# A change to a kernel

A Trainium2 kernel in raw Bass. Each change is traced through the code before it is run; then its result is given, and at the end why.

## The inputs

From the reference program:

~~~python
kernel_name = 'mk_hybrid_d1_jaxref_r8_4eb415'
~~~

The reference program's inputs, by name, type and shape:

~~~text
L0_attn_a_x: float32 [8, 256, 128]
L0_attn_a_gamma: float32 [128]
L0_attn_a_Wq: float32 [128, 1024]
L0_attn_a_Wkv: float32 [128, 128]
L0_attn_a_q_scale: float32 [64]
L0_attn_a_k_scale: float32 [64]
L0_attn_a_null_kv: float32 [2, 2, 64]
L0_attn_a_Wout: float32 [1024, 128]
L0_attn_b_Wq: float32 [128, 128]
L0_attn_b_bq: float32 [128]
L0_attn_b_Wk: float32 [128, 128]
L0_attn_b_bk: float32 [128]
L0_attn_b_Wv: float32 [128, 128]
L0_attn_b_bv: float32 [128]
L0_ffn_gate_w: float32 [8, 128]
L0_ffn_expert_bias: float32 [8]
L0_ffn_w_up: float32 [8, 176, 128]
L0_ffn_w_down: float32 [8, 128, 176]
L0_ffn_shared_w_up: float32 [176, 128]
L0_ffn_shared_w_down: float32 [128, 176]
~~~

## The kernel

This version passes the check below. Parts that the changes do not touch are left out, as marked.

~~~python
from contextlib import ExitStack
import concourse.bass as bass
from concourse import mybir
P = 128
SEQS, SEQ, DIM = 8, 256, 128
TILES = SEQ // P
HEADS, DH = 16, 64
PAIRS = HEADS // 2
NULLS = 2
PREFIX = 64
EXPERTS, HID = 8, 176
REST = HID - P
# ... lines 13 to 18 left out
TAIL = SEQ - KEYS0 - P
# ... lines 20 to 29 left out
SMALL = [("ident", P), ("nullpad", P), ("dsel", PAIRS // 2 * 32), ("ssel", 64), ("bv", P),
         ("qs_row", DH), ("ks_row", DH), ("ebias", TILES * EXPERTS), ("iota", TILES * EXPERTS),
         ("qs", 1), ("ks", 1), ("gamma", 1), ("bq", 1), ("bk", 1)]
# ... lines 33 to 49 left out
    def count(self, per, k):
        if isinstance(self.value, int):
            return max(0, per * self.value + k)
        if (per, k) not in self.held:
            self.held[per, k] = self.eng.snap(self.value * per + k)
        return self.held[per, k]
def hybrid_layer(nc, x_in, small_in, split_in, half_in, wq_in, wout_in, sdn_in, bsel_in, out, phases="AFBG"):
    ctx = ExitStack()
    with ctx:
# ... lines 59 to 92 left out
        s_k_lo = sem("k_lo")
# ... lines 94 to 126 left out
        s_q_taken = sem("q_taken")
        s_qk_scale = sem("qk_scale")
        s_qn = sem("qn")
        s_qss = sem("qss")
# ... lines 131 to 136 left out
        s_rn2 = sem("rn2")
        s_rn2T = sem("rn2T")
# ... lines 139 to 141 left out
        s_s0 = sem("s0")
# ... lines 143 to 177 left out
        bsel = sb("bsel", [P, PAIRS, P], F32R)
# ... lines 179 to 195 left out
        ident = sm("ident")
        dsel = sm("dsel").rearrange("p (r m) -> p r m", r=PAIRS // 2)
        ssel = sm("ssel").rearrange("p (u m) -> p u m", u=2)
# ... lines 199 to 213 left out
        qsq = sb("qsq", [P, PAIRS, SEQ])
        qf = sb("qf", [P, PAIRS, SEQ])
        q2 = sb("q2", [P, 2, PAIRS, 2, SEQ], F32R)
        qss_sb = sb("qss_sb", [P, SEQ])
        nw = sb("nw", [P, 4, TILES, HEADS])
        rn2 = sb("rn2", [P, TILES, P], F32R)
        rn2T = sb("rn2T", [P, SEQ], F32R)
# ... lines 221 to 245 left out
        qT = qsq[:, 0:2, :]
        kT = qsq[:, 2:4, :]
        vb = qsq[:, 4:6, :].rearrange("p a (t d) -> p a t d", t=TILES)
# ... lines 249 to 256 left out
        S1, O, DEN, M0, M1, FIN = banks[2:8]
# ... lines 258 to 299 left out
        def _(pool):
            nc.gpsimd.memset(nT_hi[:].bitcast(F32), 0.0).then_inc(s_zeros, 1)
            nc.gpsimd.memset(nT_lo[:].bitcast(F32), 0.0).then_inc(s_zeros, 1)
            nc.gpsimd.memset(rn2[:].bitcast(F32), 0.0).then_inc(s_zeros, 1)
# ... lines 304 to 309 left out
            def attend(seq, nxt, norm):
                for c in range(PAIRS):
                    buf = c % 4
                    pool.wait_ge(s_exp0, seq.count(PAIRS, c + 1))
                    alone(pool, seq)
                    for lo, n, base, step in ((0, PREFIX, PREFIX + NULLS - 1, 0), (PREFIX, KEYS0 - PREFIX, PREFIX + NULLS, 1)):
                        part = p0[:, buf, :, lo:lo + n]
                        last = nc.gpsimd.affine_select(out=part, in_=part, compare_op=ALU.is_ge, fill=0.0, base=base,
                                                       pattern=[[0, 2], [step, n]], channel_multiplier=-1)
                    last.then_inc(s_masked0, 1)
                    pool.wait_ge(s_exp1, seq.count(PAIRS, c + 1))
                    alone(pool, seq)
                    if c == ENDS:
                        nc.gpsimd.affine_select(out=p2[:], in_=p2[:], compare_op=ALU.is_ge, fill=0.0, base=0,
                                                     pattern=[[0, PAIRS], [0, 2], [1, TAIL]], channel_multiplier=-1).then_inc(s_masked2, 1)
                    part = p1[:, buf, :, 0:P]
                    nc.gpsimd.affine_select(out=part, in_=part, compare_op=ALU.is_ge, fill=0.0, base=0,
# ... lines 327 to 335 stand in the diff
            pool_rstd(pool, first, 2, 2, LN_EPS)
            pool_rstd(pool, first.step(1), 2, 1, LN_EPS)
            k_norm(first)
            pool_rstd(pool, first.step(1), 2, 2, LN_EPS)
            attend(first, True, True)
            with pool.Fori(0, 2) as i:
                for h in range(2):
                    attend(Seq(pool, i * 2 + (1 + h), (1 + h) % 2), True, True)
            attend(Seq(pool, 5, 1), True, True)
            attend(Seq(pool, 6, 0), True, False)
            attend(Seq(pool, 7, 1), False, False)
            def experts_phase(n):
                def norm(seq):
                    pool_rstd(pool, seq, 1, (2 + 2 * n) * SEQS + 1, LN_EPS)
# ... lines 350 to 360 left out
                def body(s, prev, ahead):
                    shared_square(s)
                    if ahead >= 3:
                        norm(s.step(3))
# ... lines 365 to 367 left out
                for d in range(3):
                    norm(first.step(d))
# ... lines 370 to 383 left out
        def _(dve):
            tt = nc.vector.tensor_tensor
            ts = nc.vector.tensor_scalar
            def norm_stats(src, seq, per, k):
                dve.wait_ge(s_ln_stats, seq.count(per, k - 1))
                for t in range(TILES):
                    last = nc.vector.bn_stats(stats[:, t, :], src(t))
# ... lines 391 to 396 left out
            def norm_apply(src, dst, seq, per, k):
                dve.wait_ge(s_ln_rstd, seq.count(per, k))
                for t in range(TILES):
                    last = ts(dst(t), src(t), mv[:, seq.parity, t, 0:1], rstd[:, seq.parity, t:t + 1], ALU.subtract, ALU.mult)
# ... lines 401 to 409 left out
            def norm1(seq):
                norm_stats(x_in_a(seq), seq, 2, 1)
            def norm2(seq):
                dve.wait_ge(s_nT_psum, seq.count(1, -1))
                norm_apply(x_in_a(seq), half_norm(seq, 0), seq, 2, 1)
                dve.wait_ge(s_normed, seq.count(2, 1))
                norm_stats(half_norm(seq, 0), seq, 2, 2)
            def norm3(seq):
                norm_apply(half_norm(seq, 0), half_norm(seq, 1), seq, 2, 2)
            norm1(s0)
            norm2(s0)
            norm3(s0)
# ... lines 422 to 424 left out
            tt(qk_scale[:], sm("qs"), sm("ks"), ALU.mult).then_inc(dve_prep, 1)
# ... lines 426 to 439 left out
            nc.vector.tensor_copy(bsel[:], bsel_w[:]).then_inc(s_bsel_ready, 1)
            dve.wait_ge(s_load_x[1], 16)
            norm1(s0.step(1))
            dve.wait_ge(s_zeros, 4)
            dve.wait_ge(s_qk_scale, 1)
            def nT_low(seq):
                dve.wait_ge(s_nT_hi, seq.count(1, 1))
                dve.wait_ge(s_q_psum, seq.count(4, 0))
                lo = nT_lo[:, NULLS:].rearrange("p (k w) -> p k w", w=GAP)[:, :, 0:SEQ]
                hi = nT_hi[:, NULLS:].bitcast(F32).rearrange("p (k w) -> p k w", w=GAP)[:, :, 0:SEQ]
                tt(lo, M0[:].rearrange("p (k w) -> p k w", k=2), hi, ALU.subtract).then_inc(s_nT_lo, 1)
            def kv_take(seq):
                par = seq.parity
                dve.wait_ge(s_kv_psum, seq.count(1, 1))
                dve.wait_ge(s_summed, seq.count(4, -4))
                nc.vector.tensor_copy(kv[:, par, 1:, :], M1[:, P:3 * P].rearrange("p (a b) -> p a b", a=2))
                tt(kv[:, par, 0, :], M1[:, 0:P], sm("nullpad"), ALU.add).then_inc(s_kv_chain, 1)
                dve.wait_ge(s_kv_chain, seq.count(3, 1))
                k = kv[:, par, :, 0:DH]
                tt(ksq[:], k, k, ALU.mult).then_inc(s_kv_chain, 1)
                dve.wait_ge(s_kv_chain, seq.count(3, 2))
                nc.vector.tensor_reduce(kss[:], ksq[:], AX.X, ALU.add).then_inc(s_kv_chain, 1)
                dve.wait_ge(s_kv_chain, seq.count(3, 3))
                ts(kss[:], kss[:], 1e-24, None, ALU.max).then_inc(s_kss, 1)
            def k_scale(seq):
                dve.wait_ge(s_krn, seq.count(1, 1))
                dve.wait_ge(s_kT_psum, seq.count(1, 0))
                k = kv[:, seq.parity, :, 0:DH].unsqueeze(2).to_broadcast([P, BLOCKS, 2, DH])
                r = krn[:].unsqueeze(2).unsqueeze(3).to_broadcast([P, BLOCKS, 2, DH])
                tt(kn[:].rearrange("p a (b c) -> p a b c", b=2), k, r, ALU.mult).then_inc(s_kn, 1)
            def k_low(seq):
                dve.wait_ge(s_k_hi, seq.count(1, 1))
                par = seq.parity
                tt(k_lo[:, par], M1[:, 0:3 * P].rearrange("p (a b) -> p a b", a=3), k_hi[:, par].bitcast(F32),
# ... lines 474 to 485 stand in the diff
                dve.wait_ge(s_rsqrt_chain, seq.count(13, 1))
                ts(t1.bitcast(I32), s.bitcast(I32), 1, None, ALU.logical_shift_right).then_inc(s_rsqrt_chain, 1)
                dve.wait_ge(s_rsqrt_chain, seq.count(13, 2))
                ts(y.bitcast(I32), t1.bitcast(I32), -1.0, float(0x5F3759DF), ALU.mult, ALU.add).then_inc(s_rsqrt_chain, 1)
                dve.wait_ge(s_rsqrt_chain, seq.count(13, 3))
                for step in range(3):
                    nc.vector.scalar_tensor_tensor(t1, y, -0.5, y, op0=ALU.mult, op1=ALU.mult).then_inc(s_rsqrt_chain, 1)
                    dve.wait_ge(s_rsqrt_chain, seq.count(13, 4 + 3 * step))
                    tt(t1, t1, s, ALU.mult).then_inc(s_rsqrt_chain, 1)
                    dve.wait_ge(s_rsqrt_chain, seq.count(13, 5 + 3 * step))
                    nc.vector.scalar_tensor_tensor(y, t1, 1.5, y, op0=ALU.add, op1=ALU.mult).then_inc(s_rsqrt_chain, 1)
                    dve.wait_ge(s_rsqrt_chain, seq.count(13, 6 + 3 * step))
                nc.vector.tensor_copy(rn2[:, :, 0:HEADS], y).then_inc(s_rsqrt_chain, 1)
# ... lines 499 to 505 stand in the diff
            def q_low(seq, k):
                dve.wait_ge(s_q_hi, seq.count(4, k + 1))
                par, c = seq.parity, slice(2 * k, 2 * k + 2)
                for h in range(2):
                    own, other = slice(DH * h, DH * h + DH), slice(DH - DH * h, 2 * DH - DH * h)
                    last = tt(q2[other, par, c, h, :], qf[own, c, :], q2[own, par, c, h, :].bitcast(F32), ALU.subtract)
                last.then_inc(s_q_lo, 1)
            def den_take(seq):
                dve.wait_ge(s_summed, seq.count(4, 4))
                nc.vector.tensor_copy(den_sb[:], DEN[:, 0:SEQ])
                dve.wait_ge(s_o_sb, seq.count(4, 4))
                o = o_sb[:, seq.parity, :, SEQ - TAIL:SEQ]
                tail = DEN[:, SEQ:SEQ + PAIRS * TAIL].rearrange("p (a b) -> p a b", a=PAIRS)
                tt(o, o, tail, ALU.add).then_inc(s_den_sb, 1)
            def den_invert(seq):
                dve.wait_ge(s_denT_psum, seq.count(1, 1))
                for t in range(TILES):
                    got = FIN[:, t * P:(t + 1) * P].rearrange("p (b h r) -> p b h r", b=2, h=2)[:, :, :, 0:PAIRS // 2]
                    last = nc.vector.reciprocal(rd[:, t].rearrange("p (h r b) -> p b h r", h=2, b=2), got)
                last.then_inc(s_den_chain, 1)
                dve.wait_ge(s_den_chain, seq.count(2, 1))
                nc.vector.tensor_copy(rd2[:, :, 0:HEADS], rd[:]).then_inc(s_den_chain, 1)
                dve.wait_ge(s_den_chain, seq.count(2, 2))
                tt(rd2[:, :, DH:DH + HEADS], rd[:], rd2[:, :, 0:HEADS].bitcast(F32), ALU.subtract).then_inc(s_rd2, 1)
            def o_norm(seq, k):
                dve.wait_ge(s_o_bc, seq.count(4, k + 1))
                o = o_sb[:, seq.parity, 2 * k:2 * k + 2, :]
                tt(o, o, FIN[:].rearrange("p (a b) -> p a b", a=2), ALU.mult).then_inc(s_on, 1)
# ... lines 534 to 591 stand in the diff
            attend(s0, False, True, True)
            with dve.Fori(0, 2) as i:
                for h in range(2):
                    attend(Seq(dve, i * 2 + (1 + h), (1 + h) % 2), True, True, True)
            attend(Seq(dve, 5, 1), True, True, True)
            attend(Seq(dve, 6, 0), True, True, False)
            attend(Seq(dve, 7, 1), True, False, False)
            last = Seq(dve, 7, 1)
            den_take(last)
            den_invert(last)
            for k in range(4):
                o_norm(last, k)
            add_y(last)
            def experts_phase(n):
# ... lines 606 to 614 left out
                def low(seq):
                    s = shifted(seq, n * 2 * SEQS)
                    dve.wait_ge(s_tT_hi, s.count(1, 1))
                    tt(tT_lo[:, seq.parity], M0[:, 0:SEQ], tT_hi[:, seq.parity].bitcast(F32), ALU.subtract).then_inc(s_tT_lo, 1)
# ... lines 619 to 655 left out
                def body(s, prev, ahead):
# ... lines 657 to 664 left out
                    if prev:
# ... lines 666 to 683 left out
            def causal_phase():
                def shifted(seq, by):
                    return Seq(dve, seq.value + by, seq.parity)
                def x_norm(seq):
                    l = shifted(seq, 2 * SEQS)
                    src = lambda t: x_tile(seq, t)
                    norm_stats(src, l, 1, 1 + SEQS)
                    norm_apply(src, lambda t: normed[:, seq.parity, t, :], l, 1, 1 + SEQS)
                def low(seq):
                    s = shifted(seq, SEQS)
                    dve.wait_ge(s_tT_hi, s.count(1, 1))
                    tt(tT_lo[:, seq.parity], M0[:, 0:SEQ], tT_hi[:, seq.parity].bitcast(F32), ALU.subtract).then_inc(s_tT_lo, 1)
                def kv_bias(seq):
                    par = seq.parity
                    dve.wait_ge(s_b_qk, seq.count(1, 1))
                    ts(kT[:, par], M1[:, 0:SEQ], sm("bk"), None, ALU.add).then_inc(s_b_kT, 1)
# ... lines 700 to 719 left out
                def body(s, prev, ahead):
# ... lines 721 to 736 left out
                dve.wait_ge(s_x_done, SEQS)
                experts_phase(0)
            if "B" in phases:
                dve.wait_ge(s_x_done, 2 * SEQS)
                causal_phase()
            if "G" in phases:
                dve.wait_ge(s_x_done, 3 * SEQS)
                experts_phase(1)
        @block.scalar
        def _(act):
            activate = nc.scalar.activation
            def nT_high(seq):
                act.wait_ge(s_nT_psum, seq.count(1, 1))
                act.wait_ge(s_q_psum, seq.count(4, 0))
# ... lines 751 to 757 stand in the diff
                if k == 0:
                    act.wait_ge(s_qss_psum, seq.count(1, 0))
                    act.wait_ge(s_q_lo, seq.count(4, 0))
                activate(qsq[:, pair, :], q, ACT.Square)
                activate(qf[:, pair, :], q, ACT.Copy, scale=qk_scale[:, 0:1]).then_inc(s_q_taken, 1)
            def k_high(seq):
                act.wait_ge(s_kT_psum, seq.count(1, 1))
                act.wait_ge(s_attended, seq.count(PAIRS, -PAIRS))
                nc.scalar.copy(k_hi[:, seq.parity], M1[:, 0:3 * P].rearrange("p (a b) -> p a b", a=3)).then_inc(s_k_hi, 1)
# ... lines 767 to 773 stand in the diff
                for h in range(2):
                    own = slice(DH * h, DH * h + DH)
                    last = nc.scalar.copy(q2[own, par, c, h, :], qf[own, c, :])
                last.then_inc(s_q_hi, 1)
            def rd_take(seq):
                act.wait_ge(s_rd2T_psum, seq.count(1, 1))
                nc.scalar.copy(rd2T[:], FIN[:, SEQ:2 * SEQ]).then_inc(s_rd2T, 1)
            def y_take(seq):
                act.wait_ge(s_yT_psum, seq.count(1, 1))
                nc.scalar.copy(yT_sb[:], FIN[:, 0:SEQ]).then_inc(s_yT, 1)
            def o_take(seq, k):
                act.wait_ge(s_attended, seq.count(PAIRS, 2 * k + 2))
                nc.scalar.copy(o_sb[:, seq.parity, 2 * k:2 * k + 2, :], O[:].rearrange("p (a b) -> p a b", a=2)).then_inc(s_o_sb, 1)
            def attend(seq, prev, nxt):
                n, p = seq.step(1), seq.step(-1)
                for c in range(PAIRS):
                    buf = c % 4
                    act.wait_ge(s_s0, seq.count(PAIRS, c + 1))
                    act.wait_ge(s_summed, seq.count(4, c // 2 - 1))
# ... lines 793 to 804 stand in the diff
                        if c == 1:
                            q_take(n, 0)
                        if c == 2:
# ... lines 808 to 838 stand in the diff
            with act.Fori(0, 2) as i:
                for h in range(2):
                    attend(Seq(act, i * 2 + (1 + h), (1 + h) % 2), True, True)
            attend(Seq(act, 5, 1), True, True)
# ... lines 843 to 848 stand in the diff
                off = n * SEQS
                def shifted(seq, by):
                    return Seq(act, seq.value + by, seq.parity)
                def high(seq):
                    s = shifted(seq, n * 2 * SEQS)
                    act.wait_ge(s_tT_psum, s.count(1, 1))
                    act.wait_ge(s_up, shifted(seq, off).count(7, -13))
                    nc.scalar.copy(tT_hi[:, seq.parity], M0[:, 0:SEQ]).then_inc(s_tT_hi, 1)
                def tanh(seq):
                    s = shifted(seq, off)
                    act.wait_ge(s_logits, s.count(1, 1))
                    act.wait_ge(s_gate_w, s.count(1, 0))
                    activate(th[:], M0[:, SEQ:SEQ + TILES * EXPERTS].rearrange("p (t e) -> p t e", t=TILES), ACT.Tanh,
                                  scale=0.5).then_inc(s_tanh, 1)
                def xsT_take(seq, k):
# ... lines 864 to 867 left out
                    nc.scalar.copy(xsT[:, seq.parity, 4 * k:4 * k + 4, :],
                                   (M1, DEN)[k][:].bitcast(BF16).rearrange("p (e q) -> p e q", e=4)).then_inc(s_xsT, 1)
                def relus(seq, us):
                    s = shifted(seq, off)
                    for u in us:
                        act.wait_ge(s_up, s.count(7, u + 1))
                        src = (S0[0], S0[1], S1, O)[u % 4][:].rearrange("p (a b) -> p a b", a=2)
                        if u:
                            act.wait_ge(s_hq, s.count(6, u - 6))
                            activate(hr[:, 2 * u - 2:2 * u, :], src, ACT.Relu).then_inc(s_relu, 1)
                        else:
                            act.wait_ge(s_sq_shared, s.count(1, 0))
                            activate(sr[:], src, ACT.Relu).then_inc(s_relu, 1)
                def y_take(seq):
                    act.wait_ge(s_down, shifted(seq, off).count(1, 1))
                    nc.scalar.copy(yT_sb[:], FIN[:, 0:SEQ]).then_inc(s_yT, 1)
                def body(s, prev, ahead):
# ... lines 885 to 892 left out
                    if prev:
# ... lines 894 to 904 left out
            def causal_phase():
                def high(seq):
# ... lines 907 to 909 left out
                    nc.scalar.copy(tT_hi[:, seq.parity], M0[:, 0:SEQ]).then_inc(s_tT_hi, 1)
# ... lines 911 to 921 left out
                def probT_take(seq):
                    act.wait_ge(s_b_pT, seq.count(1, 1))
                    act.wait_ge(s_b_z, seq.count(1, 0))
                    nc.scalar.copy(probT[:], DEN[:, 0:3 * P]).then_inc(s_b_probT, 1)
                def body(s, prev, ahead):
# ... lines 927 to 938 left out
                over_sequences(act, body)
            if "F" in phases:
                experts_phase(0)
            if "B" in phases:
                causal_phase()
            if "G" in phases:
                experts_phase(1)
        @block.tensor
        def _(pe):
            def mm(out_, lhsT, rhs, start=True, stop=True):
                return nc.tensor.matmul(out_, lhsT, rhs, start=start, stop=stop, skip_group_check=True)
            def mm3(out_, l_hi, l_lo, r_hi, r_lo, start=True, stop=True):
                mm(out_, l_lo, r_hi, start, False)
                mm(out_, l_hi, r_lo, False, False)
# ... lines 953 to 977 stand in the diff
                    last = mm3(dst[:, j * SEQ:(j + 1) * SEQ], wq_hi[:, c], wq_lo[:, c], nT_hi[:, rows], nT_lo[:, rows])
# ... lines 979 to 1011 stand in the diff
                pe.wait_ge(s_q_lo, seq.count(4, c // 2 + 1))
                mm(S0[c % 2][:], k_lo[:, par, 0, :], q2[:, par, c], True, False)
                mm(S0[c % 2][:], k_hi[:, par, 0, :], q2[:, par, c], False, True).then_inc(s_s0, 1)
            def sims1(seq, c):
                par = seq.parity
                if c:
                    pe.wait_ge(s_exp1, seq.count(PAIRS, c))
                late = q2[:, par, c, :, SEQ - Q1:]
                mm(S1[:, 0:2 * Q1], k_lo[:, par, 1, :], late, True, False)
                last = mm(S1[:, 0:2 * Q1], k_hi[:, par, 1, :], late, False, True)
                if c == ENDS:
                    ends = q2[:, par].rearrange("p c h q -> p (c h) q")[:, :, SEQ - TAIL:]
                    dst = S1[:, 320:320 + HEADS * TAIL]
                    mm(dst, k_lo[:, par, 2, :], ends, True, False)
                    last = mm(dst, k_hi[:, par, 2, :], ends, False, True)
                last.then_inc(s_s1, 1)
            def weigh_pair(seq, c):
# ... lines 1029 to 1033 left out
                for h in range(2):
                    mm(O[DH * h:DH * h + DH, at:at + SEQ], v[:, 0, :], p0[:, c % 4, h, :], True, False)
                pe.wait_ge(s_masked1, seq.count(PAIRS, c + 1))
                for h in range(2):
                    last = mm(O[DH * h:DH * h + DH, at + SEQ - Q1:at + SEQ], v[:, 1, :], p1[:, c % 4, h, :], False, True)
                last.then_inc(s_attended, 1)
            def sum_pairs(seq, r):
# ... lines 1041 to 1044 left out
                for b, h, rows in four:
                    mm(DEN[rows, 0:SEQ], dsel[:, r, :], p0[:, (2 * r + b) % 4, h, :], r == 0, False)
                for b, h, rows in four:
                    last = mm(DEN[rows, SEQ - Q1:SEQ], dsel[:, r, :], p1[:, (2 * r + b) % 4, h, :], False, False)
                if r == PAIRS // 2 - 1:
                    pe.wait_ge(s_masked2, seq.count(1, 1))
                    for row in range(PAIRS // 2):
                        for b, h, rows in four:
                            mm(DEN[rows, SEQ - TAIL:SEQ], dsel[:, row, :], p2[:, 2 * row + b, h, :], False, row == r)
                    for h in range(2):
                        last = mm(DEN[DH * h:DH * h + DH, SEQ:SEQ + PAIRS * TAIL], v[:, 2, :], p2[:, :, h, :])
                last.then_inc(s_summed, 1)
            def transpose_den(seq):
                pe.wait_ge(s_den_sb, seq.count(1, 1))
                for t in range(TILES):
                    last = nc.tensor.transpose(FIN[:, t * P:(t + 1) * P], den_sb[:, t * P:(t + 1) * P], ident)
                last.then_inc(s_denT_psum, 1)
            def transpose_rd(seq):
                pe.wait_ge(s_rd2, seq.count(1, 1))
                for t in range(TILES):
                    last = nc.tensor.transpose(FIN[:, SEQ + t * P:SEQ + (t + 1) * P], rd2[:, t, :].bitcast(F32), ident)
                last.then_inc(s_rd2T_psum, 1)
            def spread_rd(seq, k):
# ... lines 1068 to 1071 left out
                for j in range(2):
                    last = mm(FIN[:, j * SEQ:(j + 1) * SEQ], bsel[:, 2 * k + j, :], rd2T[:])
                last.then_inc(s_o_bc, 1)
            def project_out(seq):
                pe.wait_ge(s_on, seq.count(4, 4))
                for c in range(PAIRS):
                    last = mm(FIN[:, 0:SEQ], wout[:, c, :], o_sb[:, seq.parity, c, :], c == 0, c == PAIRS - 1)
                last.then_inc(s_yT_psum, 1)
            def transpose_y(seq):
                pe.wait_ge(s_yT, seq.count(1, 1))
                for t in range(TILES):
                    last = nc.tensor.transpose(FIN[:, SEQ + t * P:SEQ + (t + 1) * P], yT_sb[:, t * P:(t + 1) * P], ident)
                last.then_inc(s_y_psum, 1)
            def attend(seq, prev, nxt):
                n, p = seq.step(1), seq.step(-1)
                sims0(seq, 0)
                sims1(seq, 0)
                for c in range(PAIRS):
                    if c + 1 < PAIRS:
                        sims0(seq, c + 1)
                    if nxt:
                        if c == 0:
                            transpose_norms(n)
                        if c == 1:
                            project_kv(n)
                            project_q(n, 0)
                        if c == 2:
# ... lines 1099 to 1115 stand in the diff
                        if c == 2:
                            transpose_rd(p)
                        if 3 <= c <= 6:
                            spread_rd(p, c - 3)
                        if c == 7:
                            project_out(p)
                    if c + 1 < PAIRS:
                        sims1(seq, c + 1)
# ... lines 1124 to 1132 stand in the diff
            pe.wait_ge(s_load_small, 16)
            transpose_norms(s0)
            pe.wait_ge(s_split_parts, 1)
            project_kv(s0)
# ... lines 1137 to 1146 stand in the diff
                spread_rn(s0, k)
            attend(s0, False, True)
            pe.wait_ge(s_load_wout, 16)
            with pe.Fori(0, 2) as i:
                for h in range(2):
                    attend(Seq(pe, i * 2 + (1 + h), (1 + h) % 2), True, True)
            attend(Seq(pe, 5, 1), True, True)
            attend(Seq(pe, 6, 0), True, True)
            attend(Seq(pe, 7, 1), True, False)
            last = Seq(pe, 7, 1)
            transpose_den(last)
            transpose_rd(last)
            for k in range(4):
                spread_rd(last, k)
            project_out(last)
            transpose_y(last)
            def transpose_norm(seq, signals_before, ln_before):
                s = Seq(pe, seq.value + signals_before, seq.parity)
                pe.wait_ge(s_normed, Seq(pe, seq.value + ln_before, 0).count(1, 1))
                for t in range(TILES):
                    last = nc.tensor.transpose(M0[:, t * P:(t + 1) * P], normed[:, seq.parity, t, :], ident)
                last.then_inc(s_tT_psum, 1)
            def experts_phase(n):
# ... lines 1170 to 1175 left out
                def gate(seq):
                    s = shifted(seq, n * 2 * SEQS)
                    pe.wait_ge(s_tT_lo, s.count(1, 1))
                    for t in range(TILES):
                        cols = slice(t * P, (t + 1) * P)
                        last = mm3(M0[:, SEQ + t * EXPERTS:SEQ + (t + 1) * EXPERTS], tT_hi[:, seq.parity, cols],
                                   tT_lo[:, seq.parity, cols], hi_of("gate"), lo_of("gate"))
                    last.then_inc(s_logits, 1)
                def transpose_xs(seq, t):
# ... lines 1185 to 1188 left out
                    for k, dst in ((0, M1), (1, DEN)):
                        d = dst[:].bitcast(BF16).rearrange("p (e q) -> p e q", e=4)
# ... lines 1191 to 1199 left out
                def up(seq, us):
                    s = shifted(seq, off)
                    par = seq.parity
                    for u in us:
                        dst = (S0[0], S0[1], S1, O)[u % 4]
# ... lines 1205 to 1207 left out
                        for j in range(2):
                            cols = slice(j * SEQ, (j + 1) * SEQ)
                            if 1 <= u <= 4:
                                e = 2 * u - 2 + j
                                last = mm(dst[:, cols], wup[:, e, :], xsT[:, par, e, :])
                            elif u:
                                for h in range(2):
                                    e = 4 * (u - 5) + 2 * j + h
                                    last = mm(dst[DH * h:DH * h + DH, cols], wup_rest[:, e, :], xsT[:, par, e, :])
                            else:
                                last = mm3(dst[:, cols], sup_hi[:, j, :], sup_lo[:, j, :], tT_hi[:, par], tT_lo[:, par])
                        last.then_inc(s_up, 1)
                def down(seq):
# ... lines 1221 to 1224 left out
                    for u in range(12):
                        mm(FIN[:, 0:SEQ], wdn[:, u, :], hq[:, seq.parity, u, :], u == 0, False)
                    for j in range(2):
                        last = mm(FIN[:, 0:SEQ], sdn[:, j, :], sq2[:, seq.parity, j, :], False, j == 1)
# ... lines 1229 to 1231 left out
                def body(s, prev, ahead):
# ... lines 1233 to 1242 left out
                    if prev:
                        down(s.step(-1))
                    up(s, range(4, 6))
                    if prev:
# ... lines 1247 to 1261 left out
            def causal_phase():
# ... lines 1263 to 1265 left out
                def project(seq):
# ... lines 1267 to 1270 left out
                    for dst, w in ((S0[0], "wqb"), (M1, "wkb")):
                        last = mm3(dst[:, 0:SEQ], hi_of(w), lo_of(w), tT_hi[:, par], tT_lo[:, par])
# ... lines 1273 to 1278 left out
                def scores(seq):
# ... lines 1280 to 1283 left out
                    mm(O[:, 0:P], hf("identb"), hf("maskb"), True, False)
                    mm(O[:, 0:P], qT[:, par, 0:P], kT[:, par, 0:P], False, True)
                    mm(O[:, P:3 * P], qT[:, par, P:], kT[:, par, :], True, False)
                    mm(O[:, 2 * P:3 * P], hf("identb"), hf("maskb"), False, True).then_inc(s_b_s, 1)
                def attend_causal(seq):
# ... lines 1289 to 1291 left out
                    for k in range(3):
                        last = nc.tensor.transpose(DEN[:, k * P:(k + 1) * P], prob[:, par, k * P:(k + 1) * P], ident)
                    last.then_inc(s_b_pT, 1)
                def weigh(seq):
# ... lines 1296 to 1299 left out
                    mm(FIN[:, 0:P], probT[:, 0:P], vb[:, par, 0, :])
                    mm(FIN[:, P:2 * P], probT[:, P:2 * P], vb[:, par, 0, :], True, False)
                    mm(FIN[:, P:2 * P], probT[:, 2 * P:], vb[:, par, 1, :], False, True).then_inc(s_b_z, 1)
                def body(s, prev, ahead):
# ... lines 1304 to 1323 left out
def pack(inputs):
# ... lines 1325 to 1340 left out
    bsel = np.zeros((P, PAIRS, P), np.float32)
    ssel = np.zeros((P, 2, 32), np.float32)
    for c in range(PAIRS):
        for h in range(2):
            for base in (0, DH):
                bsel[base + h * PAIRS + c, c, DH * h:DH * h + DH] = 1
    for u in range(2):
        for h in range(2):
            ssel[DH * h:DH * h + DH, u, 2 * u + h] = 1
    qs, ks = arr("L0_attn_a_q_scale"), arr("L0_attn_a_k_scale")
    small = {
        "ident": np.eye(P, dtype=np.float32),
        "nullpad": rows_to(np.concatenate([nullkv[0], nullkv[1]], axis=1), P),
        "dsel": dsel.reshape(P, -1), "ssel": ssel.reshape(P, -1),
        "bv": row(arr("L0_attn_b_bv")), "qs_row": row(qs), "ks_row": row(ks),
        "ebias": np.tile(row(arr("L0_ffn_expert_bias")), (1, TILES)),
        "iota": np.tile(row(np.arange(EXPERTS, dtype=np.float32)), (1, TILES)),
        "qs": column(np.tile(qs, 2)), "ks": column(np.tile(ks, 2)), "gamma": column(arr("L0_attn_a_gamma")),
# ... lines 1359 to 1381 left out
    return {
# ... lines 1383 to 1387 left out
        "bsel": bsel,
    }
def kernel(**inputs):
# ... lines 1391 to 1398 left out
    got = run_bass_kernel_spmd(nc, [{"in_" + n: a for n, a in arrays.items()}], core_ids=[0])
    return np.asarray(got.results[0]["out"]).reshape(SEQS, SEQ, DIM)
~~~

## The check

Each version is built for the chip and then run in the instruction-level simulator with its race detector on. The run must end, and the outputs must be finite and agree with the reference within bounds. A version can fail by a data race, a semaphore race, a deadlock, NaN or inf, wrong values, a read of memory that it has not written, or a refusal by the build. The simulator fills memory that was never written with NaN and refuses most reads of bytes that still belong to an earlier tile. The race detector takes semaphore waits and drains, with what follows from them, as order. Queue order serves between TensorE's matmuls and transposes, except in the row-tile case below; on another engine it does not order a compute instruction's write after an earlier compute instruction's read, whatever the distance. It also counts as data races, when nothing orders them, two engines on one PSUM bank and 32-partition quadrant, reads included; two matmuls from different row tiles of one tiling mode into one bank and quadrant; and two Pool instructions in which different Q7 cores both read or both write the same 16 partitions, the cores being counted from each operand's start partition. A wait on an engine's compute instruction covers its earlier compute instructions. Most reads of SBUF or PSUM bytes last written under another tensor's name are refused, padding included.

## Change 1, to the kernel above

~~~diff
--- before.py
+++ after.py
@@ -327,9 +327,9 @@
                                                  pattern=[[0, 2], [1, P]], channel_multiplier=-1).then_inc(s_masked1, 1)
                     if nxt and c == 1:
                         k_norm(seq.step(1))
-                    if norm and c == 3:
+                    if norm and c == 2:
                         pool_rstd(pool, seq.step(2), 2, 1, LN_EPS)
-                    if norm and c == 5:
+                    if norm and c == 4:
                         pool_rstd(pool, seq.step(2), 2, 2, LN_EPS)
             first = Seq(pool, 0, 0)
             pool_rstd(pool, first, 2, 1, LN_EPS)
@@ -474,12 +474,12 @@
                         ALU.subtract).then_inc(s_k_lo, 1)
             def q_sums(seq):
                 dve.wait_ge(s_qss_psum, seq.count(1, 1))
-                nc.vector.tensor_copy(qss_sb[:], M1[:, 0:SEQ]).then_inc(s_qss, 1)
+                nc.vector.tensor_copy(qss_sb[:], M0[:, 0:SEQ]).then_inc(s_qss, 1)
             def q_rsqrt(seq):
                 s, y, t1 = nw[:, 0], nw[:, 1], nw[:, 2]
                 dve.wait_ge(s_qssT_psum, seq.count(1, 1))
                 for t in range(TILES):
-                    got = M0[:, t * P:(t + 1) * P].rearrange("p (g r) -> p g r", g=4)[:, :, 0:4]
+                    got = M0[:, SEQ + t * P:SEQ + (t + 1) * P].rearrange("p (g r) -> p g r", g=4)[:, :, 0:4]
                     got = got.rearrange("p g (u h) -> p h u g", u=2)
                     last = ts(s[:, t].rearrange("p (h u g) -> p h u g", h=2, u=2), got, 1e-24, None, ALU.max)
                 last.then_inc(s_rsqrt_chain, 1)
@@ -499,7 +499,7 @@
                 dve.wait_ge(s_rsqrt_chain, seq.count(13, 13))
                 tt(rn2[:, :, DH:DH + HEADS], y, rn2[:, :, 0:HEADS].bitcast(F32), ALU.subtract).then_inc(s_rn2, 1)
             def q_norm(seq, k):
-                src = (M0, M1)[k % 2]
+                src = (M1, M0)[k % 2]
                 dve.wait_ge(s_q_bc, seq.count(4, k + 1))
                 q = qf[:, 2 * k:2 * k + 2, :]
                 tt(q, q, src[:].rearrange("p (a b) -> p a b", a=2), ALU.mult).then_inc(s_qn, 1)
@@ -534,58 +534,57 @@
             def add_y(seq):
                 dve.wait_ge(s_y_psum, seq.count(1, 1))
                 tt(x_of(seq), x_of(seq), FIN[:, SEQ:2 * SEQ].rearrange("p (t d) -> p t d", t=TILES), ALU.add).then_inc(s_x_done, 1)
-            def q_finish(seq, ks):
-                for k in ks:
-                    q_norm(seq, k)
-                for k in ks:
-                    q_low(seq, k)
             def attend(seq, prev, nxt, norm):
                 n, p, far = seq.step(1), seq.step(-1), seq.step(2)
                 for c in range(PAIRS):
-                    if c == 0 and prev:
-                        den_take(p)
-                    if c == 0 and nxt:
-                        nT_low(n)
-                    if c == 1 and nxt:
-                        kv_take(n)
-                    if c == 1 and prev:
+                    if c == 0:
+                        if prev:
+                            den_take(p)
+                        q_low(seq, 2)
+                        q_low(seq, 3)
+                    if nxt:
+                        if c == 0:
+                            nT_low(n)
+                        if c == 1:
+                            kv_take(n)
+                        if c == 2:
+                            k_scale(n)
+                        if c == 3:
+                            q_sums(n)
+                        if c == 4:
+                            q_rsqrt(n)
+                            k_low(n)
+                        if c == 6:
+                            q_norm(n, 0)
+                            q_norm(n, 1)
+                        if c == 7:
+                            q_low(n, 0)
+                            q_low(n, 1)
+                            q_norm(n, 2)
+                            q_norm(n, 3)
+                    if prev and c == 1:
                         den_invert(p)
-                    if c == 2 and nxt:
-                        k_scale(n)
-                    if c == 3 and nxt:
-                        k_low(n)
-                    if c == 3 and norm:
-                        norm1(far)
-                    if c == 3 and prev:
-                        o_norm(p, 0)
-                    if c == 4 and nxt:
-                        q_sums(n)
-                    if c == 4 and prev:
-                        o_norm(p, 1)
-                    if c == 5 and nxt:
-                        q_rsqrt(n)
-                    if c == 5 and norm:
-                        norm2(far)
-                    if c == 5 and prev:
-                        o_norm(p, 2)
-                    if c == 6 and prev:
-                        o_norm(p, 3)
-                    if c == 6 and norm:
-                        norm3(far)
-                    if c == 7 and nxt:
-                        q_finish(n, (0, 1))
-                if nxt:
-                    q_finish(n, (2, 3))
+                    if norm:
+                        if c == 2:
+                            norm1(far)
+                        if c == 4:
+                            norm2(far)
+                        if c == 5:
+                            norm3(far)
+                    if prev and 3 <= c <= 6:
+                        o_norm(p, c - 3)
                 if prev:
                     add_y(p)
             nT_low(s0)
             kv_take(s0)
             k_scale(s0)
-            k_low(s0)
             q_sums(s0)
             q_rsqrt(s0)
-            q_finish(s0, (0, 1))
-            q_finish(s0, (2, 3))
+            k_low(s0)
+            for k in range(4):
+                q_norm(s0, k)
+                if k < 2:
+                    q_low(s0, k)
             norm2(s0.step(1))
             norm3(s0.step(1))
             dve.wait_ge(s_load_x[2], 16 * (SEQS - 2))
@@ -751,7 +750,7 @@
                 hi = nT_hi[:, NULLS:].rearrange("p (k w) -> p k w", w=GAP)[:, :, 0:SEQ]
                 nc.scalar.copy(hi, M0[:].rearrange("p (k w) -> p k w", k=2)).then_inc(s_nT_hi, 1)
             def q_take(seq, k):
-                src = (M0, M1, M0, M0)[k]
+                src = (M0, M1)[k % 2]
                 act.wait_ge(s_q_psum, seq.count(4, k + 1))
                 pair = slice(2 * k, 2 * k + 2)
                 q = src[:].rearrange("p (a b) -> p a b", a=2)
@@ -767,7 +766,7 @@
             def rn_take(seq):
                 act.wait_ge(s_rn2T_psum, seq.count(1, 1))
                 act.wait_ge(s_q_bc, seq.count(4, 0))
-                nc.scalar.copy(rn2T[:], M1[:, 0:SEQ]).then_inc(s_rn2T, 1)
+                nc.scalar.copy(rn2T[:], M0[:, 0:SEQ]).then_inc(s_rn2T, 1)
             def q_high(seq, k):
                 act.wait_ge(s_qn, seq.count(4, k + 1))
                 par, c = seq.parity, slice(2 * k, 2 * k + 2)
@@ -793,12 +792,20 @@
                     activate(p0[:, buf], S0[c % 2][:].rearrange("p (h q) -> p h q", h=2), ACT.Exp, bias=shift[:, 0:1]).then_inc(s_exp0, 1)
                     if c in (2, 4, 6):
                         o_take(seq, c // 2 - 1)
+                    if prev and c == 0:
+                        o_take(p, 3)
+                    if nxt and c == 7:
+                        q_high(n, 0)
+                        q_high(n, 1)
                     act.wait_ge(s_s1, seq.count(PAIRS, c + 1))
                     if c == ENDS:
                         activate(p2[:], S1[:, 320:320 + HEADS * TAIL].rearrange("p (c h q) -> p c h q", c=PAIRS, h=2), ACT.Exp,
                                  bias=shift[:, 0:1])
                     activate(p1[:, buf], S1[:, 0:2 * Q1].rearrange("p (h q) -> p h q", h=2), ACT.Exp,
                                   bias=shift[:, 0:1]).then_inc(s_exp1, 1)
+                    if c == 0:
+                        q_high(seq, 2)
+                        q_high(seq, 3)
                     if nxt:
                         if c == 0:
                             nT_high(n)
@@ -808,31 +815,24 @@
                             q_take(n, 1)
                             q_take(n, 2)
                         if c == 3:
+                            q_take(n, 3)
+                        if c == 4:
                             k_high(n)
-                            q_take(n, 3)
-                        if c == 6:
+                        if c == 5:
                             rn_take(n)
-                        if c == 7:
-                            q_high(n, 0)
-                            q_high(n, 1)
                     if prev and c == 2:
                         rd_take(p)
                     if prev and c == 7:
                         y_take(p)
-                if nxt:
-                    q_high(n, 2)
-                    q_high(n, 3)
-                o_take(seq, 3)
             s0 = Seq(act, 0, 0)
             act.wait_ge(s_zeros, 4)
             nT_high(s0)
             act.wait_ge(s_qk_scale, 1)
-            for k in range(3):
+            for k in range(4):
                 q_take(s0, k)
             k_high(s0)
-            q_take(s0, 3)
             rn_take(s0)
-            for k in range(4):
+            for k in range(2):
                 q_high(s0, k)
             act.wait_ge(s_shift, 1)
             attend(s0, False, True)
@@ -843,6 +843,7 @@
             attend(Seq(act, 6, 0), True, True)
             attend(Seq(act, 7, 1), True, False)
             last = Seq(act, 7, 1)
+            o_take(last, 3)
             rd_take(last)
             y_take(last)
             def experts_phase(n):
@@ -953,25 +954,22 @@
                 return mm(out_, l_hi, r_hi, False, stop)
             def transpose_norms(seq):
                 pe.wait_ge(s_normed, seq.count(2, 2))
-                pe.wait_ge(s_qn, seq.count(4, -1))
+                pe.wait_ge(s_qn, seq.count(4, 0))
                 for t in range(2 * TILES):
                     last = nc.tensor.transpose(M0[:, t * P:(t + 1) * P], normed[:, seq.parity, t, :], ident)
                 last.then_inc(s_nT_psum, 1)
             def project_kv(seq):
                 pe.wait_ge(s_nT_lo, seq.count(1, 1))
-                pe.wait_ge(s_qn, seq.count(4, 0))
                 for b in range(BLOCKS):
                     cols = slice(b * P, (b + 1) * P)
                     last = mm3(M1[:, cols], nT_hi[:, cols], nT_lo[:, cols], hi_of("wkv"), lo_of("wkv"))
                 last.then_inc(s_kv_psum, 1)
             def project_q(seq, k):
-                dst = (M0, M1, M0, M0)[k]
+                dst = (M0, M1)[k % 2]
                 if k == 1:
                     pe.wait_ge(s_kv_chain, seq.count(3, 1))
-                if k == 2:
-                    pe.wait_ge(s_q_taken, seq.count(4, 1))
-                if k == 3:
-                    pe.wait_ge(s_q_taken, seq.count(4, 3))
+                if k >= 2:
+                    pe.wait_ge(s_q_taken, seq.count(4, k - 1))
                 rows = slice(NULLS + GAP, NULLS + GAP + SEQ)
                 for j in range(2):
                     c = slice((2 * k + j) * P, (2 * k + j + 1) * P)
@@ -979,33 +977,34 @@
                 last.then_inc(s_q_psum, 1)
             def transpose_k(seq):
                 pe.wait_ge(s_kn, seq.count(1, 1))
-                pe.wait_ge(s_q_taken, seq.count(4, 2))
+                pe.wait_ge(s_q_taken, seq.count(4, 4))
                 for b in range(BLOCKS):
                     last = nc.tensor.transpose(M1[:, b * P:(b + 1) * P], kn[:, b, :], ident)
                 last.then_inc(s_kT_psum, 1)
             def q_squares(seq):
                 pe.wait_ge(s_q_taken, seq.count(4, 4))
-                pe.wait_ge(s_k_lo, seq.count(1, 1))
                 for c in range(PAIRS):
                     g = c % 4
-                    last = mm(M1[32 * g:32 * g + 32, 0:SEQ], ssel[:, c // 4, :], qsq[:, c, :], c < 4, c >= 4)
+                    last = mm(M0[32 * g:32 * g + 32, 0:SEQ], ssel[:, c // 4, :], qsq[:, c, :], c < 4, c >= 4)
                 last.then_inc(s_qss_psum, 1)
             def transpose_sums(seq):
                 pe.wait_ge(s_qss, seq.count(1, 1))
                 for t in range(TILES):
-                    last = nc.tensor.transpose(M0[:, t * P:(t + 1) * P], qss_sb[:, t * P:(t + 1) * P], ident)
+                    last = nc.tensor.transpose(M0[:, SEQ + t * P:SEQ + (t + 1) * P], qss_sb[:, t * P:(t + 1) * P], ident)
                 last.then_inc(s_qssT_psum, 1)
             def transpose_rn(seq):
                 pe.wait_ge(s_rn2, seq.count(1, 1))
                 for t in range(TILES):
-                    last = nc.tensor.transpose(M1[:, t * P:(t + 1) * P], rn2[:, t, :].bitcast(F32), ident)
+                    last = nc.tensor.transpose(M0[:, t * P:(t + 1) * P], rn2[:, t, :].bitcast(F32), ident)
                 last.then_inc(s_rn2T_psum, 1)
             def spread_rn(seq, k):
                 pe.wait_ge(s_rn2T, seq.count(1, 1))
+                if k == 0:
+                    pe.wait_ge(s_k_lo, seq.count(1, 1))
                 if k >= 2:
                     pe.wait_ge(s_qn, seq.count(4, k - 1))
                 for j in range(2):
-                    last = mm((M0, M1)[k % 2][:, j * SEQ:(j + 1) * SEQ], bsel[:, 2 * k + j, :], rn2T[:])
+                    last = mm((M1, M0)[k % 2][:, j * SEQ:(j + 1) * SEQ], bsel[:, 2 * k + j, :], rn2T[:])
                 last.then_inc(s_q_bc, 1)
             def sims0(seq, c):
                 par = seq.parity
@@ -1099,17 +1098,19 @@
                             project_q(n, 1)
                             project_q(n, 2)
                         if c == 3:
+                            project_q(n, 3)
+                            q_squares(n)
+                        if c == 4:
+                            transpose_sums(n)
                             transpose_k(n)
-                            project_q(n, 3)
-                        if c == 4:
-                            q_squares(n)
                         if c == 5:
-                            transpose_sums(n)
+                            transpose_rn(n)
                         if c == 6:
-                            transpose_rn(n)
-                        if c == 7:
                             spread_rn(n, 0)
                             spread_rn(n, 1)
+                        if c == 7:
+                            spread_rn(n, 2)
+                            spread_rn(n, 3)
                     if prev:
                         if c == 1:
                             transpose_den(p)
@@ -1124,9 +1125,6 @@
                     weigh_pair(seq, c)
                     if c % 2:
                         sum_pairs(seq, c // 2)
-                if nxt:
-                    spread_rn(n, 2)
-                    spread_rn(n, 3)
                 if prev:
                     transpose_y(p)
             s0 = Seq(pe, 0, 0)
@@ -1137,10 +1135,10 @@
             project_q(s0, 0)
             project_q(s0, 1)
             project_q(s0, 2)
-            transpose_k(s0)
             project_q(s0, 3)
             q_squares(s0)
             transpose_sums(s0)
+            transpose_k(s0)
             transpose_rn(s0)
             pe.wait_ge(s_bsel_ready, 1)
             for k in range(4):
~~~

### Trace

**1. Diff, hunk by hunk.**
- Pool: `pool_rstd` for `seq.step(2)` moves from c==3/5 to c==2/4.
- `q_sums` reads M0 0:256 instead of M1; `q_rsqrt` reads M0 256:512.
- `q_norm` takes k even from M1, k odd from M0.
- DVE `attend`: `q_finish` goes; `q_low(seq,2..3)` moves into c==0 of the sequence's own `attend`; `k_low`, `q_sums`, `q_rsqrt`, `q_norm` and the norms move. The prologue is reordered.
- ACT: `q_take` alternates M0/M1; `rn_take` reads M0; `k_high` moves to c==4, `rn_take` to c==5; `q_high(seq,2..3)` and `o_take(p,3)` go to the next `attend`'s c==0; `o_take(last,3)` is added.
- PE: `transpose_norms` waits s_qn `count(4, 0)`; `project_kv` loses its s_qn wait; `project_q`, `transpose_k`, `q_squares`, `transpose_sums`, `transpose_rn` and `spread_rn` get new banks or waits and new places.

**2. M0 through one middle trip, seq=3, n=4.** At c=0 `transpose_norms(4)` overwrites M0, last read by `q_norm(3,3)`, the 16th s_qn increment. It now waits `seq.count(4, 0)` = 16, so that read is over. `project_q(4,0)` follows `project_kv`, which waits s_nT_lo=5; `nT_low` itself waits s_nT_hi, so both readers are covered. `project_q(4,2)` waits s_q_taken = 16+1. `q_squares` waits 20, covering `q_take(4,2)`. `transpose_sums` writes the other half after s_qss, which rides on the copy out of M0. `transpose_rn` waits s_rn2, after `q_rsqrt` has read M0. `spread_rn(4,1)` waits s_rn2T, which rides on ACT's read. `spread_rn(4,3)` waits s_qn = 16+2, the read by `q_norm(4,1)`. Every M0 handover has a semaphore.

**3. M1 on the same trip.** Does the removed s_qn wait in `project_kv` leave `q_norm(3,2)` reading M1? PE already waited 16 in `transpose_norms`, ahead in its queue. `project_q(4,1)` waits s_kv_chain `count(3, 1)`, after both M1 reads of `kv_take`. `project_q(4,3)` waits s_q_taken 16+2, `q_take(4,1)`. `transpose_k` waits 20, covering `q_take(4,3)`. `k_high` then `k_low` read in order through s_k_hi. `spread_rn(4,0)` waits s_k_lo=5; `spread_rn(4,2)` waits s_qn 17. No two engines meet on the bank.

**4. Accumulation bits.** The PSUM page of the Trainium skill says a start clears the whole bank over the written quadrants. `q_squares` opens four quadrant groups on M0 and closes them before `transpose_sums` starts on that bank, because that waits for s_qss. Nothing open is cleared. `ssel` spans all 128 rows, so there is one row tile.

**5. Deferred `q_high`/`q_low`.** PE enters `attend(4)` with `sims0(4,0)` waiting s_q_lo 17, supplied at DVE c=7 of `attend(3)`. ACT c=0: exp0, `o_take(3,3)`, exp1, then `q_high(4,2)` waiting s_qn 19. `q_norm(4,2)` was issued at the previous c=7 and needs `spread_rn(4,2)`, also at c=7. DVE c=0: `den_take(3)` needs s_summed 16 and s_o_sb 16; the latter comes from `o_take(3,3)`, which precedes ACT's s_s1 wait. Then `q_low(4,2)` and `q_low(4,3)`. `sims0(4,4)` first asks for 19 in PE's loop c=3. No cycle is found.

**6. Overwriting `qf`, `qsq`, `q2`.** `q_take(5,3)` at ACT c=3 would overwrite the part of `qf` that `q_low(4,3)` may read. `act.wait_ge(s_q_lo, seq.count(4, 0))` = 20 holds it, and `q_low` waits s_q_hi, so ACT's own earlier reads are ordered too. `qsq` is held by s_qss_psum. `q2` has two parities; its readers lie one full sequence back, behind ACT's s_s0 and s_s1 waits.

**7. The ENDS matmul reads all eight pairs of `q2`.** Can `sims1(seq, ENDS)` run before `q_low(seq,3)`? ENDS is in a left-out line. With nxt, `project_kv(n)` at c=1 waits s_nT_lo, issued by DVE after `q_low(seq,3)`; that wait covers it for ENDS ≥ 2. For seq 7, `transpose_rd(6)` at c=2 waits s_rd2, issued after those q_lows, covering ENDS ≥ 3; `sims0` at pair 6 waits for the fourth directly. Only ENDS == 2 on the last sequence would be exposed; the printed lines do not settle that value.

**8. Trip c=2 to c=7 for blocking.** DVE c=2: `k_scale` needs Pool's `k_norm` at c=1, then `norm1(far)`, which Pool awaits at c=2 after its masks. PE c=3: `q_squares` needs `q_take(n,3)`, after exp1(3), whose `sims1(3)` was issued in loop c=2. PE c=4: `transpose_sums` needs DVE c=3. DVE c=4: `q_rsqrt` needs that transpose; `k_low` needs ACT's `k_high` after exp1(4), issued in loop c=3; `norm2(far)` needs Pool c=2. Pool c=4 then waits for `norm2`'s statistics, having already released the masks of pair 4. DVE c=5: `norm3`. PE c=5, ACT c=5, PE c=6, DVE c=6 chain rn2, rn2T, q_bc and qn. ACT c=7 `q_high(n,0..1)` needs s_qn from DVE c=6; exp1(7) follows. PE c=7 `spread_rn(n,3)` needs s_qn from c=6. All producers stand earlier.

**9. Prologue.** DVE: `k_scale`, `q_sums`, `q_rsqrt`, `k_low`, then norms with `q_low` 0 and 1. PE: `project_q(0,3)`, squares, sums, `transpose_k`, rn, four spreads. ACT: four takes, `k_high`, `rn_take`, `q_high` 0 and 1. `transpose_k` precedes `transpose_rn`, so `k_low` waiting for `k_high` after `q_rsqrt` is fed; `spread_rn(0,0)` needs s_k_lo, which follows. `q_low(0,0)` needs `q_high(0,0)`, which needs s_qn 1. The chain ends cleanly; `q_low(0,2)` waits in `attend(0)` for ACT c=0.

**10. Small buffers and the tail.** `rn2T` is held by s_q_bc `count(4, 0)`; `qss_sb` by the earlier s_qssT_psum wait; `rn2` by DVE's s_q_bc waits; `kn` by s_kT_psum. Sequence 7 has no nxt; its `q_low` 2 and 3 sit outside the nxt test and still run. `o_take(last,3)` precedes `rd_take`, feeding `den_take(last)`. s_o_sb still counts four per sequence. Wait lines of `weigh_pair` and the body of `alone` are left out; the s_o_sb order that `weigh_pair` could see is unchanged.

**11. Values.** `q_sums` reads the bank `q_squares` writes, `q_rsqrt` the half `transpose_sums` writes, `rn_take` the half `transpose_rn` writes, and `q_norm`'s `(M1, M0)` matches `spread_rn`'s. `q_take` and `project_q` both use `(M0, M1)[k % 2]`. The arithmetic is unchanged.

**12. Weighing.** No fault appears in the printed lines. The riskiest access is the late `q_low(seq,3)` against `q_take(n,3)` and the pair reads; the s_q_lo waits close it, with ENDS an unseen constant. The forecast is a pass.

Verdict before the run: it passes the check (chance of passing: 83 in 100).

### Result

The version passed the check.

## Why change 1 passed

A near version deadlocked:

~~~text
DeadlockException: Deadlock detected!
simulate(): machine quiescent with 33 timeline(s) still parked — deadlock:
  core 0 I-107: parked on SemWait { wait: SyncWait { sync_type: semaphore, id: 137, ant_name: Some("ln_stats"), wait_mode: sem_ge_imm, wait_value: Some(4), wait_reg: None }, receive_overhead_ns: 35 }
  core 0 I-2749: parked on SemWait { wait: SyncWait { sync_type: semaphore, id: 128, ant_name: Some("kT_psum"), wait_mode: sem_ge_imm, wait_value: Some(1), wait_reg: None }, receive_overhead_ns: 4 }
[cut]
~~~

From that version to this one:

~~~diff
--- before.py
+++ after.py
@@ -579,7 +579,7 @@
             kv_take(s0)
             k_scale(s0)
-            k_low(s0)
             q_sums(s0)
             q_rsqrt(s0)
+            k_low(s0)
             for k in range(4):
                 q_norm(s0, k)
~~~

The place most easily broken is the prologue order for sequence 0, because `transpose_k` now stands after `transpose_sums` on PE. `k_low(s0)` waits for `s_k_hi`. `k_high` gives that only after `s_kT_psum` reaches 1. `transpose_k` gives that only after PE has passed `transpose_sums`, which waits for `s_qss`. `q_sums(s0)` on DVE gives `s_qss`.

In this version `q_sums(s0)` and `q_rsqrt(s0)` come before `k_low(s0)`, so each wait in this chain is fed by an instruction that does not stand behind it. The near version has `k_low(s0)` first: DVE waits for ACT, ACT for PE, and PE for a DVE instruction behind the wait.

The message fits. I-2749, parked on `kT_psum` at 1, is likely `k_high(s0)`, since `k_scale(s0)` asks only for 0. I-107, on `ln_stats` at 4, is likely Pool's last prologue `pool_rstd`, fed by `norm2(s0.step(1))` behind the stuck `k_low`; that helper's body is left out, and the message is cut.

In the kernel before the change, `transpose_k(s0)` preceded `q_squares` on PE, so the early `k_low(s0)` was fed. The deciding rule comes from the code: each engine meets its waits in its own queue order.

On a chip. No chip run of this version is shown, and a pass in the simulator leaves that open.

The trace in hindsight. The forecast was right. Step 9 decided it: "`k_low` waiting for `k_high` after `q_rsqrt` is fed" rules out the cycle that the near version ran into. Step 8 checks the same order inside `attend`.

Step 7 is false in "Only ENDS == 2 on the last sequence would be exposed". By its own count `project_kv(n)` covers only ENDS ≥ 2, so ENDS 0 or 1 would be exposed too, on every sequence. The constant is left out; the pass indicates that its real value is not an exposed one.

Step 10 left waits of `weigh_pair` and the body of `alone` unseen; the pass settles them for the simulator.

To carry over. When a change moves a producer later in one engine's queue, follow the new cycle of waits through every engine, in the prologue as well as in the steady loop, since the two are ordered by separate lines.
